# A change to a kernel

A Trainium2 kernel in raw Bass. Each change is traced through the code before it is run; then its result is given, and at the end why.

## The inputs

From the reference program:

~~~python
kernel_name = 'mk_flamingo_gated_d1_seqx_r8_338a50'
~~~

The reference program's inputs, by name, type and shape:

~~~text
x: float32 [128, 64, 128]
ctx_1024: float32 [128, 64, 128]
mask_1x1xSxS2_ff0: float32 [1, 1, 64, 64]
mask_BxS2_ik0: int32 [128, 64]
g_xattn: float32 [1]
g_ffn: float32 [1]
L0_xattn_Wq: float32 [128, 128]
L0_xattn_bq: float32 [128]
L0_xattn_Wk: float32 [128, 128]
L0_xattn_bk: float32 [128]
L0_xattn_Wv: float32 [128, 128]
L0_xattn_bv: float32 [128]
L0_xattn_Wo: float32 [128, 128]
L0_xattn_bo: float32 [128]
L0_ffn_router_w: float32 [128, 8]
L0_ffn_router_b: float32 [8]
L0_ffn_w1: float32 [8, 128, 512]
L0_ffn_b1: float32 [8, 512]
L0_ffn_gate: float32 [8, 512]
L0_ffn_w2: float32 [8, 512, 128]
L0_ffn_b2: float32 [8, 128]
L0_ffn_sw1: float32 [128, 256]
L0_ffn_sb1: float32 [256]
L0_ffn_sgate: float32 [256]
L0_ffn_sw2: float32 [256, 128]
L0_ffn_sb2: float32 [128]
L0_ffn_shared_weight: float32 []
L0_ffn_ln_g: float32 [128]
L0_ffn_ln_b: float32 [128]
~~~

## The kernel

This version passes the check below. Parts that the changes do not touch are left out, as marked.

~~~python
from contextlib import ExitStack
import numpy as np
import concourse.bass as bass
from concourse import mybir
from concourse.alu_op_type import AluOpType as ALU
ACT = mybir.ActivationFunctionType
F32 = mybir.dt.float32
BF16 = mybir.dt.bfloat16
I32 = mybir.dt.int32
F32R = mybir.dt.float32r
X = mybir.AxisListType.X
P = 128
D = 128
H = 16
DK = D // H
# ... lines 16 to 18 left out
E = 8
F = 512
FS = 256
QT = 4
QW = QT * D
VS = 48
ROW = D + 2
SL = 256
# ... lines 27 to 34 left out
C_JM = C_TRI + P
# ... lines 36 to 40 left out
def split(ve, done, high, low, x):
    sem, then = done
    ve.tensor_copy(high, x).then_inc(sem, 1)
    then()
    ve.tensor_tensor(low, x, high.bitcast(F32), ALU.subtract).then_inc(sem, 1)
def product(pe, out, a, b):
    (ah, al), (bh, bl) = a, b
    pe.matmul(out, ah, bh, start=True, stop=False)
    pe.matmul(out, ah, bl, start=False, stop=False)
    return pe.matmul(out, al, bh, start=False, stop=True)
# ... lines 51 to 65 left out
def bass_kernel(nc, a, out):
    NT = a["x"].shape[0] // 2
    TOK = NT * P
# ... lines 69 to 77 left out
def wait_alone(eng, s, value, passed):
    eng.wait_ge(s, value)
    eng.sem_inc(passed, 1)
def tools(nc, ctx):
    def sb(name, shape, dt=F32):
        return ctx.enter_context(nc.sbuf_tensor(name, shape, dt))
    def sem(name):
        return ctx.enter_context(nc.semaphore(name))
# ... lines 86 to 88 left out
def shared_memory(nc, ctx, NT):
    sb, sem = tools(nc, ctx)
    m = Shared()
    m.x_all = sb("x_all", [P, NT * D])
    m.xn2T = sb("xn2T", [P, NT * D])
    m.weight = sb("weight", [P, NT, 2])
    m.cst = sb("cst", [P, C_TOKEN + NT + steps_listed(NT)])
    m.gates = sb("gates", [P, 4])
    m.count = sb("count", [P, E])
# ... lines 98 to 100 left out
    m.sw1 = sb("sw1", [P, FS])
    m.sw2 = sb("sw2", [P, FS // P, D])
    m.scols = sb("scols", [P, 3, FS // P])
    m.sb2_row = sb("sb2_row", [P, D])
    m.ln_row = sb("ln_row", [P, 2, D])
    m.shared_in = sem("shared_in")
    m.banks = [ctx.enter_context(nc.psum_tensor(f"bank{i}", [P, 512], F32)) for i in range(8)]
# ... lines 108 to 113 left out
def attention(nc, a, NT, lists, m):
    NQ = NT // QT
    x_all, xn2T, weight, cst, gates, count = m.x_all, m.xn2T, m.weight, m.cst, m.gates, m.count
    xn2, slots, scattered, banks = m.xn2, m.slots, m.scattered, m.banks
# ... lines 118 to 120 left out
    with ExitStack() as ctx:
        sb, sem = tools(nc, ctx)
# ... lines 123 to 139 left out
        keep = sb("keep", [P, QW])
# ... lines 141 to 200 left out
        def need(eng, s, item, per=1, k=None, total=NT, apart=False):
# ... lines 202 to 207 left out
            if apart and not isinstance(item, int):
                wait_alone(eng, s, item * per + k, passed)
            else:
                eng.wait_ge(s, item * per + k)
# ... lines 212 to 225 left out
        block = ctx.enter_context(nc.Block())
        @block.sync
        def _(sp):
            sp.dma_start(cst[:, :], a["consts"]).then_inc(const_in, 16)
            for t, n in ((w_att, "w_att"), (srcm, "src_mask"), (router, "router"), (cols[:, 0:3], "b_att")):
                sp.dma_start(t if n == "b_att" else t[:], a[n]).then_inc(const_in, 16)
            sp.dma_start(bo_tmp[:, :], a["bo"].unsqueeze(0).broadcast_to([P, D])).then_inc(const_in, 16)
            sp.dma_start(gates[:, 0:3], a["gates"].unsqueeze(0).broadcast_to([P, 3])).then_inc(const_in, 16)
            def load(q, par):
                need(sp, cT_done, q - 2, total=NQ)
                need(sp, mask_ready, q - 2, total=NQ)
                need(sp, keep_ready, q - 2, total=NQ)
                rows = bass.ds(q * QW, QW)
                done = quad_in[par]
                sp.dma_start(x_all[:, cols_of(q * QT, QT)].rearrange("p (t d) -> p t d", t=QT),
                             x_rows[rows, :].rearrange("(t p) d -> p t d", p=P)).then_inc(done, 16)
                sp.dma_start(ctx_in[:, par, :].rearrange("p (t d) -> p t d", t=QT),
                             c_rows[rows, :].rearrange("(t p) d -> p t d", p=P)).then_inc(done, 16)
                pads = pad_mask[bass.ds(q * 2 * QT, 2 * QT), :]
                for b in range(2):
                    src = pads.rearrange("(t b) k -> b t k", b=2)[b:b + 1].broadcast_to([S, QT, S])
                    sp.dma_start(pad_q[b * S:(b + 1) * S, par], src).then_inc(done, 16)
                sp.dma_start(pad_k[:, par].rearrange("p (b k) -> p b k", k=S),
                             pads.unsqueeze(0).broadcast_to([P, 2 * QT, S])).then_inc(done, 16)
            load(0, 0)
            load(1, 1)
            if NQ // 2 > 1:
                with sp.Fori(1, NQ // 2) as j:
                    load(j * 2, 0)
                    load(j * 2 + 1, 1)
            sp.dma_start(m.sw1[:, :], a["sw1"]).then_inc(m.shared_in, 16)
            for i, n in enumerate(("sgate", "sb1")):
                sp.dma_start(m.scols[:, i, :], a[n]).then_inc(m.shared_in, 16)
            sp.dma_start(m.sw2[:, :, :], a["sw2"].rearrange("(c f) d -> f c d", f=P)).then_inc(m.shared_in, 16)
            sp.dma_start(m.sb2_row[:, :], a["sb2"].unsqueeze(0).broadcast_to([P, D])).then_inc(m.shared_in, 16)
            for i, n in enumerate(("ln_g", "ln_b")):
                sp.dma_start(m.ln_row[:, i, :], a[n].unsqueeze(0).broadcast_to([P, D])).then_inc(m.shared_in, 16)
        LOADS = 5
        CONSTS = 16 * 7
        def quad_loaded(eng, j, par, dq, apart=False):
# ... lines 266 to 269 left out
        def _(pe):
# ... lines 271 to 390 left out
        def _(ve):
            ve.wait_ge(const_in, CONSTS)
            ve.tensor_copy(tri_bf[:, :], cst[:, C_TRI:C_TRI + P]).then_inc(setup_dve, 1)
            ve.tensor_copy(count[:, :], cst[:, C_BASE:C_BASE + E]).then_inc(setup_dve, 1)
            ve.tensor_scalar(cols[:, 3:4], cols[:, 0:1], float(DK) ** -0.5, None, ALU.mult).then_inc(setup_dve, 1)
            ve.tensor_copy(bv_mat[:, :], cols[:, 2:3].broadcast_to([P, P])).then_inc(setup_dve, 1)
            ve.wait_ge(setup_pe, 1)
            ve.wait_ge(setup_act, 1)
            ve.tensor_tensor(bo_tmp[:, :], att_ps[:, 0:D], bo_tmp[:, :], ALU.add).then_inc(setup_dve, 1)
            ve.wait_ge(setup_dve, 5)
            ve.tensor_scalar(bo_row[:, :], bo_tmp[:, :], gates[:, 0:1], None, ALU.mult).then_inc(setup_dve, 1)
# ... lines 402 to 406 left out
            ve.tensor_scalar(gates[:, 2:3], gates[:, 2:3], 1.0, None, ALU.add).then_inc(setup_dve, 1)
            ve.wait_ge(setup_dve, 10)
            ve.reciprocal(gates[:, 2:3], gates[:, 2:3]).then_inc(setup_dve, 1)
# ... lines 410 to 425 left out
            def add_mask(n, u, par, q, h):
# ... lines 427 to 430 left out
                ve.tensor_tensor(prob[:, u, h * 512:(h + 1) * 512].rearrange("p (h k) -> p h k", k=S),
                                 sc_ps[h][:, :].rearrange("p (h k) -> p h k", k=S),
                                 mask[:, par, u, :].unsqueeze(1).broadcast_to([P, H // 2, S]),
                                 ALU.add).then_inc(masked, 1)
# ... lines 435 to 438 left out
            def add_out(n, u, q):
                need(ve, wo_done, n)
                need(ve, xb_ready, q, total=NQ)
                xs = x_all[:, cols_of(n)]
                ve.scalar_tensor_tensor(out=xs, in0=out_ps[:, 0:D], scalar=gates[:, 0:1], in1=xs,
                                        op0=ALU.mult, op1=ALU.add).then_inc(x2_ready, 1)
            def out_stats(n, u):
                need(ve, x2_ready, n, apart=True)
                ve.bn_stats(st2[:, u, :], x_all[:, cols_of(n)]).then_inc(stats2, 1)
            def in_stats(j, par, q, dq):
                quad_loaded(ve, j, par, dq, apart=True)
                for t in range(QT):
                    ve.bn_stats(st1[:, t, :], x_all[:, cols_of((q + dq) * QT + t)]).then_inc(stats1, 1)
# ... lines 452 to 519 left out
            def route_b(i, q, par):
# ... lines 521 to 528 left out
                elif i == 1:
                    ve.tensor_scalar(s2, p2, 1.0, None, ALU.add).then_inc(rb_step, 1)
                elif i == 2:
                    need(ve, pref_copied, q, per=2, k=1, total=NQ)
                    ve.tensor_tensor(count[:, :], out_ps[:, P + QT * E:P + (QT + 1) * E], count[:, :],
                                     ALU.add).then_inc(pref_copied, 1)
# ... lines 535 to 540 left out
                elif i == 5:
# ... lines 542 to 546 left out
                    ve.tensor_reduce(slotf[:, :, 1], rt[:, 1], X, ALU.add).then_inc(rb_step, 1)
# ... lines 548 to 554 left out
            def keys(q):
# ... lines 556 to 558 left out
                ve.scalar_tensor_tensor(out=kT[:, :], in0=fb_ps[:, :], scalar=cols[:, 1:2], in1=keep[:, :],
                                        op0=ALU.add, op1=ALU.mult).then_inc(kT_ready, 1)
# ... lines 561 to 608 left out
        def _(ac):
            ac.wait_ge(const_in, CONSTS)
            ac.activation(gates[:, 0:2], gates[:, 0:2], ACT.Tanh).then_inc(setup_act, 1)
            ac.activation(gates[:, 2:3], gates[:, 2:3], ACT.Exp, scale=-1.0).then_inc(setup_act, 1)
            ac.wait_ge(setup_dve, 9)
            ac.wait_ge(setup_pool, 3)
            def step(j):
                for v in range(2 * QT):
# ... lines 617 to 619 left out
                    if u == 3 and exists(q + 2, NQ):
                        need(ac, ln_step, q + 2, per=LN_STEPS, total=NQ + 4)
                        need(ac, xT_done, q + 1, total=NQ)
                        for t in range(QT):
                            ac.activation(xn[:, t * P:(t + 1) * P], x_all[:, cols_of((q + 2) * QT + t)], ACT.Identity,
                                          bias=ln_s[:, t:t + 1], scale=ln_r[:, t:t + 1]).then_inc(xn_ready, 1)
# ... lines 626 to 647 left out
                    if u == 1 and exists(q - 2, NQ):
                        need(ac, ln_step, q + 2, per=LN_STEPS, total=NQ + 4)
                        need(ac, scattered[par], j - 2, per=16 * 2 * QT, total=NQ // 2)
                        for t in range(QT):
                            ac.activation(xn2[:, par, t, 0:D], x_all[:, cols_of((q - 2) * QT + t)], ACT.Identity,
                                          bias=ln_s[:, QT + t:QT + t + 1], scale=ln_r[:, QT + t:QT + t + 1])\
                              .then_inc(xn2_ready, 1)
                    if u == 1 and exists(q + 1, NQ):
                        need(ac, q_done, q + 1, total=NQ)
                        for g in range(NG):
                            r = slice(32 * g, 32 * g + 32)
                            ac.activation(qg[r, 1 - par, g, :], fa_ps[r, :], ACT.Identity, bias=cols[r, 3:4],
                                          scale=float(DK) ** -0.5).then_inc(q_ready, 1)
                    if u == 2 and exists(q - 2, NQ):
                        need(ac, lg_done, q - 2, total=NQ)
                        ac.activation(LT[:, :], fb_ps[:, 0:P], ACT.Identity, bias=rb).then_inc(LT_ready, 1)
                        ac.dma_start(xn2T[:, cols_of((q - 2) * QT, QT)], x2T[:, par, :]).then_inc(x2T_kept[par], 16)
                    if u == 2 and exists(q + 1, NQ):
                        need(ac, kT_ready, q + 1, total=NQ)
                        for i in range(HG):
                            dst = kbd[:, 1 - par, :, i, :]
                            ac.activation(dst, kT[:, :].rearrange("p (b k) -> p b k", k=S), ACT.Copy,
                                          scale=cst[:, C_JM + i:C_JM + i + 1]).then_inc(k_ready, 1)
# ... lines 671 to 682 left out
        def _(po):
            po.memset(qg[:, :, :, :], 0.0).then_inc(setup_pool, 1)
            po.memset(vb[:, :, :, :, :], 0.0).then_inc(setup_pool, 1)
            po.memset(ones_bf[:, :], 1.0).then_inc(setup_pool, 1)
            po.memset(head_ones[:, :], 0.0).then_inc(setup_pool, 1)
            po.wait_ge(setup_pool, 4)
            for c in range(2):
                po.memset(head_ones[c * S:(c + 1) * S, 16 + DK * c:16 + DK * c + DK], 1.0).then_inc(setup_pool, 1)
            po.wait_ge(setup_pool, 6)
            po.wait_ge(const_in, CONSTS)
            po.wait_ge(setup_dve, 9)
# ... lines 694 to 696 left out
            def step(j):
                for v in range(2 * QT):
# ... lines 699 to 701 left out
                    if exists(n, NT):
                        need(po, maxed, n)
                        ps = prob[:, u, :].rearrange("p (h k) -> p h k", k=S)
                        po.tensor_tensor(ps, ps, mx[:, u, :].unsqueeze(2).broadcast_to([P, H, S]),
                                         ALU.subtract).then_inc(subbed, 1)
                    if u == 0 and exists(q + 1, NQ):
                        p2 = quad_loaded(po, j, par, 1)
                        need(po, kT_ready, q, total=NQ, apart=True)
                        po.tensor_scalar(keep[:, :], pad_k[:, p2, :], 0, 0.0, ALU.is_equal, ALU.is_equal).then_inc(keep_ready, 1)
                        po.tensor_scalar(mask[:, p2], pad_q[:, p2], 0, NEG, ALU.is_equal, ALU.mult).then_inc(mask_tmp, 1)
                        need(po, mask_tmp, q + 1, total=NQ)
                        po.tensor_tensor(mask[:, p2], mask[:, p2], srcm[:, :].unsqueeze(1).broadcast_to([P, QT, S]),
                                         ALU.add).then_inc(mask_ready, 1)
                        need(po, xn_ready, q + 1, per=QT, total=NQ, apart=True)
                        xs = x_all[:, cols_of((q + 1) * QT, QT)].rearrange("p (t d) -> p t d", t=QT)
                        po.tensor_tensor(xs, xs, bo_row[:, :].unsqueeze(1).broadcast_to([P, QT, D]),
                                         ALU.add).then_inc(xb_ready, 1)
# ... lines 719 to 721 left out
                        scatter(q - 3, 1 - par, range(2, 5))
                    if u == 3 and exists(q - 3, NQ - 2):
                        scatter(q - 3, 1 - par, range(5, 8))
            loop(po, step, J0, J1)
def experts(nc, a, NT, REGION, lists, results, m):
# ... lines 727 to 742 stand in the diff
        b1g_c = sb("b1g_c", [P, FC, E])
        b2_row = sb("b2_row", [P, E, D])
        pad_rows = sb("pad_rows", [P, E + 1, 2, ROW])
        tf = sb("tf", [P, 4, E])
        trips = sb("trips", [P, E], I32)
# ... lines 748 to 754 left out
        meta = sb("meta", [P, 2, 2, 2])
        b2_now = sb("b2_now", [P, 2, D])
        destf = sb("destf", [P, 2, 2])
        dest = sb("dest", [P, 2, 2, 1], I32)
        rT = sb("rT", [P, 2, 2, SL])
# ... lines 760 to 787 stand in the diff
            return eng.value_load(expert_of[0:1, bass.ds(t, 1)], min_val=0, max_val=E - 1)
        block = ctx.enter_context(nc.Block())
        @block.sync
        def _(sp):
            sp.dma_start(gate_c[:, :, :], a["gate"]).then_inc(biases_in, 16)
            sp.dma_start(b1g_c[:, :, :], a["b1"]).then_inc(biases_in, 16)
            sp.dma_start(b2_row[:, :, 0:D], a["b2"].unsqueeze(0).broadcast_to([P, E, D])).then_inc(biases_in, 16)
            sp.wait_ge(table_ready, 1)
            sp.wait_ge(pads_ready, 2)
            for e in range(E):
                at = sp.value_load(ends[0:1, e:e + 1], min_val=e * REGION, max_val=e * REGION + TOK)
                sp.dma_start(lists[bass.ds(at, SL), :].rearrange("(t p) d -> p t d", p=P), pad_rows[:, e])\
                  .then_inc(pads_in, 16)
            for i in range(3):
                sp.dma_start(lists[E * REGION + i * SL:E * REGION + (i + 1) * SL, :]
                             .rearrange("(t p) d -> p t d", p=P), pad_rows[:, E]).then_inc(pads_in, 16)
            sp.wait_ge(pads_in, 16 * (E + 3))
            for i in range(2):
                sp.wait_ge(m.scattered[i], 16 * 2 * QT * (NQ // 2))
            def load(t, par, wait=True):
                at = sp.value_load(row_of[0:1, bass.ds(t, 1)], min_val=0, max_val=E * REGION + 2 * SL)
                if wait:
                    sp.wait_ge(turned, t - 1)
                    sp.wait_ge(meta_read, t - 1)
                sp.dma_start(rows[:, par], lists[bass.ds(at, SL), :].rearrange("(t p) d -> p t d", p=P))\
                  .then_inc(rows_in[par], 16)
            load(0, 0, False)
            load(1, 1, False)
            iterations(sp, lambda t, par, i: load(t + 2, par))
            n = sp.value_load(pairs[0:1, 0:1], min_val=TOK // SL, max_val=(T - 3) // 2)
            for i in range(2):
                wait_apart(sp, rows_in[i], n * 16 + 16)
                wait_apart(sp, sent[i], n * 32)
# ... lines 821 to 855 stand in the diff
                    pe.wait_ge(rT_ready, t * 2 - 2)
                for h in range(2):
                    last = pe.transpose(t_ps[par][:, h * P:(h + 1) * P], rows[:, par, h, 0:D], ident)
                last.then_inc(turned, 1)
            def first_layer(t, par):
                pe.wait_ge(rT_ready, t * 2 + 2)
                pe.wait_ge(w1_ready, t + 1)
                if not isinstance(t, int) or t >= 2:
                    pe.wait_ge(gelued, (t - 1) * FC)
                for c in range(FC):
                    last = product(pe, h_ps[par][c // 2][:, (c % 2) * SL:(c % 2 + 1) * SL],
                                   [w1_now[:, par, i, c * P:(c + 1) * P].bitcast(F32R) for i in range(2)],
                                   [rT[:, par, i, :].bitcast(F32R) for i in range(2)])
                    if c % 2:
                        last.then_inc(h_done, 1)
            def second_layer(t, par, e):
                if not isinstance(t, int) or t >= 2:
                    pe.wait_ge(y_ready, t - 1)
                for h in range(2):
                    for c in range(FC):
                        if h == 0:
                            pe.wait_ge(gelued, t * FC + c + 1)
                        last = pe.matmul(y_ps[par][:, h * D:(h + 1) * D], hT[:, par, c, h * P:(h + 1) * P],
                                      w2[:, bass.ds(e, 1), c, :].rearrange("p a d -> p (a d)"),
                                      start=(c == 0), stop=(c == FC - 1))
# ... lines 881 to 891 stand in the diff
                second_layer(t, par, expert(pe, t))
            iterations(pe, body)
# ... lines 894 to 917 stand in the diff
                if not isinstance(t, int) or t >= 2:
                    ac.wait_ge(y_done, t - 1)
                for c in range(FC):
                    if c == 2:
                        if not isinstance(t, int) or t >= 2:
                            ac.wait_ge(y_ready, t - 1)
                        ac.activation(b2_now[:, par, :], b2_row[:, bass.ds(e, 1), :].rearrange("p a d -> p (a d)"),
                                      ACT.Copy).then_inc(b2_ready, 1)
                    if c % 2 == 0:
                        ac.wait_ge(h_done, t * HB + c // 2 + 1)
                    ac.activation(hT[:, par, c, :], h_ps[par][c // 2][:, (c % 2) * SL:(c % 2 + 1) * SL], ACT.Gelu,
                                  bias=b1g_c[:, c, bass.ds(e, 1)], scale=gate_c[:, c, bass.ds(e, 1)])\
                      .then_inc(gelued, 1)
            iterations(ac, body)
# ... lines 932 to 952 stand in the diff
              .then_inc(shared_scaled, 1)
            steps = [0]
            def then(ins):
                steps[0] += 1
                ins.then_inc(plan_step, 1)
                ve.wait_ge(plan_step, steps[0])
            n, cum, gap = tf[:, 0], tf[:, 1], tf[:, 2]
            def table(part):
                if part == 0:
                    then(ve.tensor_tensor(n, count[:, :], cst[:, C_BASE:C_BASE + E], ALU.subtract))
                    then(ve.tensor_scalar(n, n, float(SL - 1), None, ALU.add))
                    then(ve.tensor_copy(trips[:, :], n))
                    then(ve.tensor_scalar(trips[:, :], trips[:, :], SL.bit_length() - 1, None,
                                          ALU.logical_shift_right))
                    then(ve.tensor_copy(cum, trips[:, :]))
                    then(ve.tensor_scalar(gap, cum, -float(SL), float(REGION), ALU.mult, ALU.add))
                elif part == 1:
                    for e in range(1, E):
                        then(ve.tensor_tensor(cum[:, e:e + 1], cum[:, e - 1:e], cum[:, e:e + 1], ALU.add))
                elif part == 2:
                    then(ve.tensor_tensor(begun[:, :, :],
                                          cst[:, C_TOKEN + NT:C_TOKEN + NT + T].unsqueeze(2).broadcast_to([P, T, E]),
                                          cum.unsqueeze(1).broadcast_to([P, T, E]), ALU.is_ge))
                    then(ve.tensor_reduce(step_f[:, 0], begun[:, :, :], X, ALU.add))
                    then(ve.tensor_scalar(expert_of[:, :], step_f[:, 0], float(E - 1), None, ALU.min))
                else:
                    then(ve.tensor_tensor(begun[:, :, :], begun[:, :, :], gap.unsqueeze(1).broadcast_to([P, T, E]),
                                          ALU.mult))
                    then(ve.tensor_reduce(step_f[:, 1], begun[:, :, :], X, ALU.add))
                    then(ve.scalar_tensor_tensor(out=row_of[:, :], in0=cst[:, C_TOKEN + NT:C_TOKEN + NT + T],
                                                 scalar=float(SL), in1=step_f[:, 1], op0=ALU.mult, op1=ALU.add))
                    then(ve.tensor_scalar(tf[:, 3, 0:1], cum[:, E - 1:E], 1.0, None, ALU.add))
# ... lines 985 to 1010 stand in the diff
                if not isinstance(t, int) or t >= 2:
                    ve.wait_ge(dest_ready, t - 1)
                ve.tensor_copy(meta[:, par], rows[:, par, :, D:ROW]).then_inc(meta_read, 1)
            def take_rows(t, par):
                ve.wait_ge(turned, t + 1)
                if not isinstance(t, int) or t >= 2:
                    ve.wait_ge(h_done, (t - 1) * HB)
                split(ve, (rT_ready, lambda: ve.wait_ge(rT_ready, t * 2 + 1)), rT[:, par, 0, :].bitcast(F32R),
                      rT[:, par, 1, :].bitcast(F32R), t_ps[par][:, 0:SL])
            def take_weights(t, par):
                e = expert(ve, t)
                if not isinstance(t, int) or t >= 2:
                    wait_apart(ve, h_done, (t - 1) * HB)
                ve.tensor_copy(w1_now[:, par, :, :].rearrange("p i f -> p (i f)").bitcast(F32R),
                               w1[:, bass.ds(e, 1), :, :].rearrange("p a i f -> p (a i f)").bitcast(F32R))\
                  .then_inc(w1_ready, 1)
            def take_dest(t, par, i):
                wait_apart(ve, meta_read, t + 1)
                ve.tensor_scalar(destf[:, par], meta[:, par, :, 0], step_f[:, 0, bass.ds(t, 1)], -float(TOK),
                                 ALU.is_equal, ALU.mult).then_inc(destf_ready, 1)
                if not isinstance(i, int) or i >= 1:
                    ve.wait_ge(sent[par], i * 32)
                wait_apart(ve, destf_ready, t + 1)
                ve.tensor_tensor(dest[:, par, :, 0], destf[:, par], meta[:, par, :, 1], ALU.add).then_inc(dest_ready, 1)
            ve.wait_ge(table_ready, 1)
# ... lines 1036 to 1042 stand in the diff
            take_weights(2, 0)
            def body(t, par, i):
                take_rows(t + 2, par)
                take_weights(t + 3, 1 - par)
                take_dest(t, par, i)
                ve.wait_ge(b2_ready, t + 1)
                ve.wait_ge(y_done, t + 1)
# ... lines 1050 to 1056 stand in the diff
                scatter_rows(po, lists, m, par, range(2 * QT))
            po.memset(pad_rows[:, :, :, :], 0.0).then_inc(pads_ready, 1)
            po.wait_ge(pads_ready, 1)
            po.memset(pad_rows[:, :, :, D:D + 1], -1.0)
            for e in range(E + 1):
                for h in range(2):
# ... lines 1063 to 1075 stand in the diff
                wait_apart(po, y_ready, t + 1)
                for h in range(2):
                    po.indirect_dma_start(results[:, :], bass.IndirectOffsetOnAxis(ap=dest[:, par, h, :], axis=0),
                                          y[:, par, h, :], None).then_inc(sent[par], 16)
            iterations(po, body)
def combine(nc, a, NT, results, out, m):
    GT = 2 * QT
    GW = GT * D
# ... lines 1084 to 1090 stand in the diff
        yin = sb("yin", [P, 2, 2, GT, D])
        second = sb("second", [P, 2, GT, D])
        acc = sb("acc", [P, 3, GT, D])
        normed = sb("normed", [P, 2, GT, D])
        st = sb("st", [P, 2, GT, 6])
        mv = sb("mv3", [P, GT, 2])
        tmp = sb("tmp", [P, 3, GT])
# ... lines 1098 to 1103 stand in the diff
        stored = [sem(f"stored{i}") for i in range(2)]
        N_STEPS = 14
        A_STEPS = GT + 1
        block = ctx.enter_context(nc.Block())
        def parts(g):
            return [(0, GT)] if g < NGR - 1 else [(0, H), (H, GT)]
        @block.sync
        def _(sp):
            def load(g):
                if g >= 2:
                    sp.wait_ge(acc_step, (g - 1) * A_STEPS)
                for k in range(2):
                    sp.dma_start(yin[:, g % 2, k], results[g * GW + k * TOK:g * GW + k * TOK + GW, :]
# ... lines 1117 to 1122 stand in the diff
                if t == 0:
# ... lines 1124 to 1132 stand in the diff
                ve.wait_ge(acc_step, g * A_STEPS + GT)
                ve.tensor_tensor(acc[:, g % 3], acc[:, g % 3], second[:, g % 2], ALU.add).then_inc(acc_step, 1)
            def stats(g, t):
                if t == 0:
                    ve.wait_ge(acc_step, g * A_STEPS + A_STEPS)
                ve.bn_stats(st[:, g % 2, t, :], acc[:, g % 3, t, :]).then_inc(stat_step, 1)
            def norm(i, g):
# ... lines 1140 to 1144 left out
                if i == 0:
                    if g >= 2:
                        ve.wait_ge(scaled, (g - 1) * GT)
                    ve.wait_ge(stat_step, g * GT + GT)
                    for t in range(GT):
                        ins = ve.bn_aggr(mv[:, t, :], st[:, par, t, :])
                elif i == 1:
                    ins = ve.tensor_scalar(v, mv[:, :, 1], EPS, None, ALU.add)
# ... lines 1153 to 1166 left out
            def finish(g):
                for i, (lo, hi) in enumerate(parts(g)):
                    ve.wait_ge(scaled, g * GT + hi)
# ... lines 1170 to 1175 left out
                    ve.tensor_tensor(res[:, g % 2, lo:hi], res[:, g % 2, lo:hi],
                                     x_all[:, (g * GT + lo) * D:(g * GT + hi) * D].rearrange("p (t d) -> p t d", d=D),
                                     ALU.add).then_inc(res_step, 1)
# ... lines 1179 to 1190 left out
            for i in range(N_STEPS):
                norm(i, NGR - 1)
            finish(NGR - 2)
            finish(NGR - 1)
        @block.scalar
        def _(ac):
            def weigh(g):
                ac.wait_ge(y_in[g % 2], (g // 2) * 32 + 32)
                if g >= 2:
                    ac.wait_ge(acc_step, (g - 1) * A_STEPS)
                for t in range(GT):
                    ac.activation(second[:, g % 2, t, :], yin[:, g % 2, 1, t, :], ACT.Copy,
                                  scale=weight[:, g * GT + t, 1:2]).then_inc(weighed, 1)
            def scale(g):
                ac.wait_ge(n_step, g * N_STEPS + N_STEPS)
                if g >= 2:
                    ac.wait_ge(res_step, (g - 1) * 2)
                for t in range(GT):
                    ac.activation(normed[:, g % 2, t, :], acc[:, g % 3, t, :], ACT.Identity, bias=rr[:, g % 2, 1, t:t + 1],
                                  scale=rr[:, g % 2, 0, t:t + 1]).then_inc(scaled, 1)
            def store(g):
                for i, (lo, hi) in enumerate(parts(g)):
# ... lines 1213 to 1221 stand in the diff
                if g + 2 < NGR:
                    weigh(g + 2)
            store(NGR - 1)
            for i in range(2):
                ac.wait_ge(stored[i], 8 * NGR + 16 * i)
def build_inputs(inputs):
# ... lines 1228 to 1235 left out
    f32["gates"] = np.concatenate([g["g_xattn"], g["g_ffn"], g["L0_ffn_shared_weight"].reshape(1)])
# ... lines 1237 to 1241 left out
    for n in ("w1", "b1", "gate", "w2", "b2", "sw1", "sb1", "sgate", "sw2", "sb2", "ln_g", "ln_b"):
# ... lines 1243 to 1260 left out
~~~

## The check

Each version is built for the chip and then run in the instruction-level simulator with its race detector on. The run must end, and the outputs must be finite and agree with the reference within bounds. A version can fail by a data race, a semaphore race, a deadlock, NaN or inf, wrong values, a read of memory that it has not written, or a refusal by the build. The simulator fills memory that was never written with NaN and refuses most reads of bytes that still belong to an earlier tile.

## Change 1, to the kernel above

~~~diff
--- before.py
+++ after.py
@@ -727,16 +727,12 @@
     TOK = NT * P
     NQ = NT // QT
     FC = F // P
-    SC = FS // P
     HB = FC * SL // 512
     T = steps_listed(NT)
-    xn2T, cst, gates, count, banks = m.xn2T, m.cst, m.gates, m.count, m.banks
-    sw1, sw2, scols, sb2_row, shared_in = m.sw1, m.sw2, m.scols, m.sb2_row, m.shared_in
+    cst, gates, count, banks = m.cst, m.gates, m.count, m.banks
+    sw2, scols, sb2_row, shared_in = m.sw2, m.scols, m.sb2_row, m.shared_in
     with ExitStack() as ctx:
         sb, sem = tools(nc, ctx)
-        hs = sb("hs", [P, 2, SC, QW])
-        sw1_hl = sb("sw1_hl", [P, 2, FS])
-        xs_hl = sb("xs_hl", [P, 2, 2, QW])
         w1 = sb("w1", [P, E, 2, F])
         w2 = sb("w2", [P, E, FC, D])
         gate_c = sb("gate_c", [P, FC, E])
@@ -760,28 +756,29 @@
         w1_now = sb("w1_now", [P, 2, 2, F])
         hT = sb("hT", [P, 2, FC, SL])
         y = sb("y", [P, 2, 2, D])
-        sh_ps, sy_ps = [banks[0:2], banks[2:4]], banks[4:6]
         h_ps, y_ps, t_ps = [banks[0:2], banks[2:4]], banks[4:6], banks[6:8]
-        biases_in, w1_in, w2_in = sem("biases_in"), sem("w1_in"), sem("w2_in")
+        biases_in, w2_in = sem("biases_in"), sem("w2_in")
+        w1_in = [sem(f"w1_in{i}") for i in range(2)]
         shared_scaled, biases_ready = sem("shared_scaled"), sem("biases_ready")
-        sh_done, sh_gelued, sy_done, kept = (sem(n) for n in ("sh_done", "sh_gelued", "sy_done", "kept"))
         plan_step, pads_ready, pads_in, table_ready = (sem(n) for n in ("plan_step", "pads_ready", "pads_in", "table_ready"))
         rows_in = [sem(f"rows_in{i}") for i in range(2)]
         meta_read, turned, rT_ready = (sem(n) for n in ("meta_read", "rows_turned", "rT_ready"))
         h_done, gelued, y_done, y_ready = (sem(n) for n in ("h_done", "gelued", "y_done", "y_ready"))
         destf_ready, dest_ready, w1_ready, b2_ready = (sem(n) for n in ("destf_ready", "dest_ready", "w1_ready", "b2_ready"))
-        w_split, sw1_split, xs_split = sem("w_split"), sem("sw1_split"), sem("xs_split")
+        w_split = sem("w_split")
         sent = [sem(f"sent{i}") for i in range(2)]
-        biased = sem("biased")
         passed = sem("e_passed")
         SHARED_IN = 16 * 7
+        HEAD = 8
+        assert HEAD // 2 < TOK // SL
         def wait_apart(eng, s, value):
             wait_alone(eng, s, value, passed)
-        def iterations(eng, body):
+        def iterations(eng, body, head=1):
             n = eng.value_load(pairs[0:1, 0:1], min_val=TOK // SL, max_val=(T - 3) // 2)
-            body(0, 0, 0)
-            body(1, 1, 0)
-            with eng.Fori(1, n) as i:
+            for i in range(head):
+                body(i * 2, 0, i)
+                body(i * 2 + 1, 1, i)
+            with eng.Fori(head, n) as i:
                 body(i * 2, 0, i)
                 body(i * 2 + 1, 1, i)
         def expert(eng, t):
@@ -821,35 +818,6 @@
         @block.tensor
         def _(pe):
             ident = cst[:, C_ID:C_ID + P]
-            def hidden(q, par):
-                for c in range(SC):
-                    if not isinstance(q, int) or q >= 2:
-                        pe.wait_ge(sh_gelued, (q - 2) * SC + c + 1)
-                    if c == 0:
-                        pe.wait_ge(xs_split, q * 2 + 2)
-                    product(pe, sh_ps[par][c][:, :],
-                            [sw1_hl[:, i, c * P:(c + 1) * P].bitcast(F32R) for i in range(2)],
-                            [xs_hl[:, par, i, :].bitcast(F32R) for i in range(2)]).then_inc(sh_done, 1)
-            def second(q, par):
-                pe.wait_ge(sh_gelued, q * SC + SC)
-                if not isinstance(q, int) or q >= 2:
-                    pe.wait_ge(kept, q - 1)
-                for t in range(QT):
-                    for c in range(SC):
-                        last = pe.matmul(sy_ps[par][:, t * D:(t + 1) * D], hs[:, par, c, t * P:(t + 1) * P],
-                                      sw2[:, c, :], start=(c == 0), stop=(c == SC - 1))
-                last.then_inc(sy_done, 1)
-            pe.wait_ge(shared_in, SHARED_IN)
-            pe.wait_ge(sw1_split, 2)
-            hidden(0, 0)
-            hidden(1, 1)
-            pe.wait_ge(shared_scaled, 3)
-            second(0, 0)
-            with pe.Fori(1, NQ // 2) as j:
-                hidden(j * 2, 0)
-                second(j * 2 - 1, 1)
-                hidden(j * 2 + 1, 1)
-                second(j * 2, 0)
             def turn(t, par, i):
                 pe.wait_ge(rows_in[par], i * 16 + 16)
                 if not isinstance(t, int) or t >= 2:
@@ -881,11 +849,8 @@
                 last.then_inc(y_done, 1)
             for t in range(2):
                 turn(t, t, 0)
-            second(NQ - 1, 1)
-            pe.wait_ge(sh_gelued, NQ * SC)
             first_layer(0, 0)
             pe.wait_ge(w2_in, 32)
-            pe.wait_ge(kept, NQ)
             def body(t, par, i):
                 first_layer(t + 1, 1 - par)
                 turn(t + 2, par, i + 1)
@@ -894,24 +859,11 @@
         @block.scalar
         def _(ac):
             halves = [slice(k * E // 2, (k + 1) * E // 2) for k in range(2)]
-            for es in halves:
-                ac.dma_start(w1[:, es, 1, :], a["w1"][es].rearrange("e d f -> d e f")).then_inc(w1_in, 16)
+            for k, es in enumerate(halves):
+                ac.dma_start(w1[:, es, 1, :], a["w1"][es].rearrange("e d f -> d e f")).then_inc(w1_in[k], 16)
             for es in halves:
                 ac.dma_start(w2[:, es], a["w2"][es].rearrange("e (c f) d -> f e c d", f=P)).then_inc(w2_in, 16)
-            ac.wait_ge(shared_scaled, 1)
-            def shared_gelu(q, par):
-                for c in range(SC):
-                    if c == 0 and (not isinstance(q, int) or q >= 2):
-                        ac.wait_ge(sy_done, q - 1)
-                    ac.wait_ge(sh_done, q * SC + c + 1)
-                    ac.activation(hs[:, par, c, :], sh_ps[par][c][:, :], ACT.Gelu, bias=scols[:, 2, c:c + 1],
-                                  scale=scols[:, 0, c:c + 1]).then_inc(sh_gelued, 1)
-            shared_gelu(0, 0)
-            shared_gelu(1, 1)
-            with ac.Fori(1, NQ // 2) as j:
-                shared_gelu(j * 2, 0)
-                shared_gelu(j * 2 + 1, 1)
-            ac.wait_ge(biases_ready, 1)
+            ac.wait_ge(biases_ready, 2)
             ac.wait_ge(table_ready, 1)
             def body(t, par, i):
                 e = expert(ac, t)
@@ -932,21 +884,7 @@
         @block.vector
         def _(ve):
             ve.wait_ge(shared_in, SHARED_IN)
-            def split_tokens(q, par):
-                if not isinstance(q, int) or q >= 2:
-                    wait_apart(ve, sh_done, (q - 1) * SC)
-                split(ve, (xs_split, lambda: wait_apart(ve, xs_split, q * 2 + 1)), xs_hl[:, par, 0, :].bitcast(F32R),
-                      xs_hl[:, par, 1, :].bitcast(F32R), xn2T[:, bass.ds(q * QW, QW)])
-            def keep(q, par):
-                ve.wait_ge(sy_done, q + 1)
-                out = xn2T[:, bass.ds(q * QW, QW)].rearrange("p (t d) -> p t d", d=D)
-                ve.tensor_tensor(out, sy_ps[par][:, :].rearrange("p (t d) -> p t d", d=D),
-                                 sb2_row[:, :].unsqueeze(1).broadcast_to([P, QT, D]), ALU.add).then_inc(kept, 1)
-            split(ve, (sw1_split, lambda: ve.wait_ge(sw1_split, 1)), sw1_hl[:, 0, :].bitcast(F32R),
-                  sw1_hl[:, 1, :].bitcast(F32R), sw1[:, :])
-            split_tokens(0, 0)
             ve.tensor_tensor(scols[:, 2, :], scols[:, 0, :], scols[:, 1, :], ALU.mult).then_inc(shared_scaled, 1)
-            split_tokens(1, 1)
             ve.tensor_scalar(sw2[:, :, :], sw2[:, :, :], gates[:, 2:3], None, ALU.mult).then_inc(shared_scaled, 1)
             ve.tensor_scalar(sb2_row[:, :], sb2_row[:, :], gates[:, 2:3], None, ALU.mult).then_inc(shared_scaled, 1)
             ve.tensor_scalar(m.ln_row[:, :, :], m.ln_row[:, :, :], gates[:, 1:2], None, ALU.mult)\
@@ -985,26 +923,17 @@
                     then(ve.tensor_copy(pairs[:, :], tf[:, 3, 0:1]))
                     then(ve.tensor_scalar(pairs[:, :], pairs[:, :], 1, None, ALU.logical_shift_right))
                     ve.tensor_copy(ends[:, :], count[:, :]).then_inc(table_ready, 1)
-            for q in range(4):
-                table(q)
-                split_tokens(q + 2, q % 2)
-                keep(q, q % 2)
+            for part in range(4):
+                table(part)
             ve.wait_ge(biases_in, 48)
             ve.tensor_tensor(b1g_c[:, :, :], b1g_c[:, :, :], gate_c[:, :, :], ALU.mult).then_inc(biases_ready, 1)
-            first = max(4, NQ - 2 - E)
-            for q in range(4, first):
-                split_tokens(q + 2, q % 2)
-                keep(q, q % 2)
-            ve.wait_ge(w1_in, 32)
-            es = 0
-            for q in range(first, NQ - 1):
-                if q + 2 < NQ:
-                    split_tokens(q + 2, q % 2)
-                keep(q, q % 2)
-                while es < E and (q == NQ - 2 or es * (NQ - 2 - first) < E * (q + 1 - first)):
-                    split(ve, (w_split, lambda: ve.wait_ge(w_split, es * 2 + 1)), w1[:, es, 0, :].bitcast(F32R),
-                          w1[:, es, 1, :].bitcast(F32R), w1[:, es, 1, :])
-                    es += 1
+            ve.wait_ge(shared_scaled, 4)
+            ve.tensor_tensor(b2_row[:, :, :], b2_row[:, :, :], sb2_row[:, :].unsqueeze(1).broadcast_to([P, E, D]),
+                             ALU.add).then_inc(biases_ready, 1)
+            for es in range(E):
+                ve.wait_ge(w1_in[2 * es // E], 16)
+                split(ve, (w_split, lambda: ve.wait_ge(w_split, es * 2 + 1)), w1[:, es, 0, :].bitcast(F32R),
+                      w1[:, es, 1, :].bitcast(F32R), w1[:, es, 1, :])
             ve.wait_ge(w_split, 2 * E)
             def take_meta(t, par, i):
                 ve.wait_ge(rows_in[par], i * 16 + 16)
@@ -1036,7 +965,6 @@
             take_weights(0, 0)
             take_rows(0, 0)
             take_weights(1, 1)
-            keep(NQ - 1, 1)
             for t in range(2):
                 take_meta(t, t, 0)
             take_rows(1, 1)
@@ -1050,7 +978,13 @@
                 ve.tensor_tensor(y[:, par], y_ps[par][:, 0:2 * D].rearrange("p (h d) -> p h d", d=D),
                                  b2_now[:, par, 0:D].unsqueeze(1).broadcast_to([P, 2, D]), ALU.add).then_inc(y_ready, 1)
                 take_meta(t + 2, par, i + 1)
-            iterations(ve, body)
+                if isinstance(t, int) and t < HEAD:
+                    for q in range(t * NQ // HEAD, (t + 1) * NQ // HEAD):
+                        add_bias(q)
+            def add_bias(q):
+                xs = m.x_all[:, q * QW:(q + 1) * QW].rearrange("p (t d) -> p t d", t=QT)
+                ve.tensor_tensor(xs, xs, m.ln_row[:, 1, :].unsqueeze(1).broadcast_to([P, QT, D]), ALU.add)
+            iterations(ve, body, HEAD // 2)
         @block.gpsimd
         def _(po):
             for par in range(2):
@@ -1063,13 +997,6 @@
                     last = po.tensor_scalar(pad_rows[:, e, h, D + 1:ROW], cst[:, C_PART:C_PART + 1],
                                             float(2 * TOK + e * SL + h * P), None, ALU.add)
             last.then_inc(pads_ready, 1)
-            po.wait_ge(shared_scaled, 4)
-            def add_bias(q):
-                xs = m.x_all[:, bass.ds(q * QW, QW)].rearrange("p (t d) -> p t d", t=QT)
-                po.tensor_tensor(xs, xs, m.ln_row[:, 1, :].unsqueeze(1).broadcast_to([P, QT, D]), ALU.add)\
-                  .then_inc(biased, 1)
-            with po.Fori(0, NQ) as q:
-                add_bias(q)
             po.wait_ge(table_ready, 1)
             def body(t, par, i):
                 po.wait_ge(dest_ready, t + 1)
@@ -1084,7 +1011,9 @@
     H = GT // 2
     NGR = NT // GT
     TOK = NT * P
-    x_all, shared, weight, ln_row = m.x_all, m.xn2T, m.weight, m.ln_row
+    SC = FS // P
+    x_all, xn2T, weight, ln_row = m.x_all, m.xn2T, m.weight, m.ln_row
+    sw1, sw2, scols, banks = m.sw1, m.sw2, m.scols, m.banks
     out_rows = out.rearrange("b s d -> (b s) d")
     with ExitStack() as ctx:
         sb, sem = tools(nc, ctx)
@@ -1098,6 +1027,9 @@
         tmi = sb("tmi", [P, GT], I32)
         rr = sb("rr", [P, 2, 2, GT])
         res = sb("res", [P, 2, GT, D])
+        hs = sb("hs", [P, 2, SC, QW])
+        sh_ps, sy_ps = [banks[0:2], banks[2:4]], banks[4:8]
+        sh_done, sh_gelued, sy_done = (sem("c_" + n) for n in ("sh_done", "sh_gelued", "sy_done"))
         y_in = [sem(f"y_in{i}") for i in range(2)]
         weighed, acc_step, stat_step, n_step, scaled, res_step = (
             sem("c_" + n) for n in ("weighed", "acc_step", "stat_step", "n_step", "scaled", "res_step"))
@@ -1117,6 +1049,28 @@
                                  .rearrange("(t p) d -> p t d", p=P)).then_inc(y_in[g % 2], 16)
             for g in range(NGR):
                 load(g)
+        @block.tensor
+        def _(pe):
+            def hidden(q):
+                for c in range(SC):
+                    if q >= 2:
+                        pe.wait_ge(sh_gelued, (q - 2) * SC + c + 1)
+                    pe.matmul(sh_ps[q % 2][c][:, :], sw1[:, c * P:(c + 1) * P], xn2T[:, q * QW:(q + 1) * QW],
+                              start=True, stop=True).then_inc(sh_done, 1)
+            def shared(q):
+                pe.wait_ge(sh_gelued, q * SC + SC)
+                if q >= 4:
+                    pe.wait_ge(acc_step, (q - 4) // 2 * A_STEPS + (q % 2 + 1) * QT)
+                for t in range(QT):
+                    for c in range(SC):
+                        last = pe.matmul(sy_ps[q % 4][:, t * D:(t + 1) * D], hs[:, q % 2, c, t * P:(t + 1) * P],
+                                         sw2[:, c, :], start=(c == 0), stop=(c == SC - 1))
+                last.then_inc(sy_done, 1)
+            hidden(0)
+            for q in range(NGR * 2):
+                if q + 1 < NGR * 2:
+                    hidden(q + 1)
+                shared(q)
         @block.vector
         def _(ve):
             def share(g, t):
@@ -1124,9 +1078,11 @@
                     ve.wait_ge(y_in[g % 2], (g // 2) * 32 + 32)
                     if g >= 3:
                         ve.wait_ge(scaled, (g - 2) * GT)
+                if t % QT == 0:
+                    ve.wait_ge(sy_done, g * 2 + t // QT + 1)
                 ve.scalar_tensor_tensor(out=acc[:, g % 3, t, :], in0=yin[:, g % 2, 0, t, :],
                                         scalar=weight[:, g * GT + t, 0:1],
-                                        in1=shared[:, (g * GT + t) * D:(g * GT + t + 1) * D],
+                                        in1=sy_ps[(g * 2 + t // QT) % 4][:, t % QT * D:(t % QT + 1) * D],
                                         op0=ALU.mult, op1=ALU.add).then_inc(acc_step, 1)
             def add_second(g):
                 ve.wait_ge(weighed, g * GT + GT)
@@ -1213,9 +1169,21 @@
                     ac.wait_ge(res_step, g * 2 + 2 * i + 2)
                     ac.dma_start(out_rows[g * GW + lo * P:g * GW + hi * P, :].rearrange("(t p) d -> p t d", p=P),
                                  res[:, g % 2, lo:hi]).then_inc(stored[g % 2], 16)
-            weigh(0)
-            weigh(1)
+            def gelu(q):
+                if q >= 2:
+                    ac.wait_ge(sy_done, q - 1)
+                for c in range(SC):
+                    ac.wait_ge(sh_done, q * SC + c + 1)
+                    ac.activation(hs[:, q % 2, c, :], sh_ps[q % 2][c][:, :], ACT.Gelu, bias=scols[:, 2, c:c + 1],
+                                  scale=scols[:, 0, c:c + 1]).then_inc(sh_gelued, 1)
+            for g in range(2):
+                gelu(g * 2)
+                gelu(g * 2 + 1)
+                weigh(g)
             for g in range(NGR):
+                if g + 2 < NGR:
+                    gelu(g * 2 + 4)
+                    gelu(g * 2 + 5)
                 scale(g)
                 if g >= 1:
                     store(g - 1)
~~~

### Trace

1. Inventory, in diff order.
 - `experts` header: drops `SC`, `xn2T`, `sw1`, `hs`, `sw1_hl`, `xs_hl`.
 - Semaphores: `w1_in` becomes a pair; `sh_done`, `sh_gelued`, `sy_done`, `kept`, `sw1_split`, `xs_split`, `biased` go. `HEAD = 8`, and `iterations` takes `head`.
 - PE in `experts`: the shared-expert matmuls go, with waits on `sh_gelued` and `kept`.
 - ACT in `experts`: `shared_gelu` goes; the wait becomes `biases_ready` 2.
 - DVE in `experts`: token splitting and `keep` go. `b2_row += sb2_row` arrives; the `w1` splits become one loop; `add_bias` moves here from Pool.
 - `combine`: new `hs`, banks 0-3 as `sh_ps`, 4-7 as `sy_ps`, three semaphores, a PE program, a PSUM operand in `share`, and `gelu` on ACT.

2. `w1_in`. Each half has one DMA adding 16 to its own semaphore. `ve.wait_ge(w1_in[2 * es // E], 16)` gives index 0 for es 0..3 and 1 for es 4..7. The full 16 of a DMA's own semaphore means all its data landed, as the Trainium skill states on its DMA page. The split of `w1[:, es, 1, :]` in place reads x for `high`, waits `es * 2 + 1`, then writes `low`. `w_split` 2E is awaited before `take_weights(0, 0)`. Closed.

3. Bias fold. `biases_in` gets three DMAs, 48, awaited before `b1g_c`; `b2_row` is among the three. `shared_scaled` is raised for `scols`, `sw2`, `sb2_row` and `ln_row`, so `ve.wait_ge(shared_scaled, 4)` covers the scaled `sb2_row`. `biases_ready` then reaches 2, and ACT waits 2 before `b2_now` is copied. The operands are SBUF, shapes [P, E, D] against a broadcast of [P, D]. Ordering closes.

4. Is the fold the same arithmetic? Before, `sb2_row` was added once per token by `keep`. Now it is in each y row, and `combine` forms w0·y0 + w1·y1. That adds (w0 + w1)·sb2, equal only when the two weights sum to 1. The lines that write `weight` are left out. Two weights per token fit a normalised top-two router, but nothing printed proves it. This stays a residual doubt, not a finding.

5. `iterations(ve, body, HEAD // 2)`. DVE unrolls i = 0..3, t = 0..7, then `Fori(4, n)`. The assert gives 4 < TOK // SL, and n has that minimum, so no step runs that the others skip. With integer t = 5, i = 2: `take_rows(7, 1)` waits `turned` 8, `h_done` 6·HB and `rT_ready` 15; the symbolic body would give the same numbers. `take_dest` waits `sent[1]` 64. Other engines keep head 1, with the same step sequence.

6. Do the extra `value_load`s exhaust registers? DVE now has 3 + 8 + 2 expert loads and n, 14. SP in the same block has 8 `ends`, 2 + 4 `row_of`, and n twice, 16. So the new count is below one already built on another engine.

7. `add_bias` on DVE. It is defined after `body` but before `iterations` calls it. For t 0..7 the ranges `t * NQ // HEAD` to `(t + 1) * NQ // HEAD` tile 0..NQ exactly, once each. `ln_row` is scaled under `shared_scaled` 4, which DVE has waited. No printed line in `experts` touches `x_all` otherwise. It has no increment, and its reader `finish` is in the next block; the old Pool version's `biased` had no printed waiter either, so the ordering already came from the block boundary. Both inputs and output start at partition 0, hence one quadrant.

8. Removed waits in `experts`. `kept` and `sh_gelued` protected banks 0-5 from overlap with `h_ps` and `y_ps`. Nothing of the shared expert now uses those banks there. Pool's wait on `shared_scaled` served only `add_bias`. ACT's dropped `shared_scaled` 1 served only `scols`. Each wait leaves with its user.

9. Operands of the new PE code. `hidden` multiplies `sw1` slices [128, 128] by `xn2T[:, q * QW : ...]` [128, 512], all F32, into one full bank each. `xn2T` is no longer overwritten by `keep`, so it still holds the transposed tokens. `sw1` came in under `shared_in` 112, awaited by DVE in `experts`; the seven DMAs agree. `scols[:, 2, :]` and `sw2` were scaled there too. `xn2T`'s final DMA wait is in omitted attention lines; the old `experts` read it even earlier. Plain F32 in place of three F32R products matches the second layer's existing form.

10. Hidden banks. `hidden(q)` waits `sh_gelued` (q-2)·2 + c + 1. For q = 2, c = 0 that is 1: gelu(0, 0) has read bank 0. For c = 1 it is 2. `gelu(q)` waits `sh_done` 2q + c + 1. `hs[:, q % 2]` is rewritten only after `sy_done` q-1, meaning shared(q-2) is complete. MATMULs complete in program order, as the Trainium skill's TensorE page states, so the count on the last matmul covers the bank.

11. Output banks. shared(4) writes bank 4 and waits `acc_step` 0·9 + 4: share(0, 0..3) has read it. q = 5 waits 8 for bank 5; q = 6 waits 9 + 4 = 13; q = 7 waits 17. These need `add_second(g)` between share(g) and share(g+1); its own wait of g·9 + 8 and the `stats` wait of g·9 + 9 fix that order. The reader waits `sy_done` 2g + t // 4 + 1, so it starts after the whole bank. Within a bank four groups run one after another; `start` of group t clears bits but not the finished data of group t-1, as the Trainium skill's PSUM page says. `share` has one PSUM tensor input, `in1`, beside SBUF `in0` and a pointer scalar; legal on DVE.

12. Deadlock over the new ACT order? ACT runs gelu 0, 1, weigh 0, gelu 2, 3, weigh 1, then at g: gelu 2g+4, 2g+5, scale(g), store(g-1), weigh(g+2). PE runs h0, h1, s0, h2, s1, h3, s2, h4, s3 and so on.
 - gelu(4) needs s2 and h4; s2 needs gelu(2), h4 needs gelu(2). Both are earlier.
 - gelu(6), at g = 1, needs s4, which needs gelu(4) and share(0, 0..3). Nothing there needs scale(1).
 - share(3) needs gelu(6), gelu(7), placed after scale(0), weigh(2). But add_second(2), ahead of share(3) by step 11, already needs weigh(2). So no edge is tighter than the old ones.
 - Last: at g = NGR-3, gelu reaches 2·NGR - 1, the final hidden. PE has NGR·2 quads. Closed.

13. Space. `hs` adds 8 KiB in `combine`. Its listed large buffers are yin 16, second 8, acc 12, normed 8, res 8 KiB: 60 with `hs`. `experts` alone holds w1 32, w2 16, pad_rows 9 and more in its own scope, which shrank. No limit is approached.

14. Weighing. The riskiest new access is PE overwriting a `sy_ps` bank that `share` still reads; `pe.wait_ge(acc_step, (q - 4) // 2 * A_STEPS + (q % 2 + 1) * QT)` closes it. The bias fold remains, resting on weights that sum to one in lines not printed. No fault was established, so the version is expected to pass.

Verdict before the run: it passes the check (chance of passing: 83 in 100).

### Result

The version passed the check. It also gave the right result on a Trainium2 chip.

## Why change 1 passed

A near version failed with a semaphore race:

~~~text
SemaphoreRace: DVE (I-7434) waits for semaphore $157 w1_in >= 16, which can be met by Activation (I-7117) (incremented it to 16) and also by Activation (I-7118) (incremented it to 32): on hardware the wait may pass after either.
~~~

From that version to this one:

~~~diff
--- before.py
+++ after.py
@@ -758,5 +758,6 @@
         y = sb("y", [P, 2, 2, D])
         h_ps, y_ps, t_ps = [banks[0:2], banks[2:4]], banks[4:6], banks[6:8]
-        biases_in, w1_in, w2_in = sem("biases_in"), sem("w1_in"), sem("w2_in")
+        biases_in, w2_in = sem("biases_in"), sem("w2_in")
+        w1_in = [sem(f"w1_in{i}") for i in range(2)]
         shared_scaled, biases_ready = sem("shared_scaled"), sem("biases_ready")
         plan_step, pads_ready, pads_in, table_ready = (sem(n) for n in ("plan_step", "pads_ready", "pads_in", "table_ready"))
@@ -859,6 +860,6 @@
         def _(ac):
             halves = [slice(k * E // 2, (k + 1) * E // 2) for k in range(2)]
-            for es in halves:
-                ac.dma_start(w1[:, es, 1, :], a["w1"][es].rearrange("e d f -> d e f")).then_inc(w1_in, 16)
+            for k, es in enumerate(halves):
+                ac.dma_start(w1[:, es, 1, :], a["w1"][es].rearrange("e d f -> d e f")).then_inc(w1_in[k], 16)
             for es in halves:
                 ac.dma_start(w2[:, es], a["w2"][es].rearrange("e (c f) d -> f e c d", f=P)).then_inc(w2_in, 16)
@@ -931,5 +932,5 @@
                              ALU.add).then_inc(biases_ready, 1)
             for es in range(E):
-                ve.wait_ge(w1_in, 16 + 16 * (2 * es // E))
+                ve.wait_ge(w1_in[2 * es // E], 16)
                 split(ve, (w_split, lambda: ve.wait_ge(w_split, es * 2 + 1)), w1[:, es, 0, :].bitcast(F32R),
                       w1[:, es, 1, :].bitcast(F32R), w1[:, es, 1, :])
~~~

The near version broke at the load of `w1`. The kernel before the change used one `w1_in` for both half loads but waited `ve.wait_ge(w1_in, 32)`, which only both DMAs together can meet. The new loop starts splitting after the first half, so it needs to know which half has landed.

The near version asked the shared count: `ve.wait_ge(w1_in, 16 + 16 * (2 * es // E))`. For es 0 to 3 that is 16. The message says this wait can be met by Activation (I-7117) "and also by" Activation (I-7118). These are the two half loads of the Activation loop: the message names the semaphore `w1_in`, and no other printed line increments it. A wait for 16 therefore does not say that the first half is in.

This version has `w1_in = [sem(f"w1_in{i}") for i in range(2)]`, increments `w1_in[k]` and waits `ve.wait_ge(w1_in[2 * es // E], 16)`. Each semaphore gets a single DMA, so 16 has one meaning. The deciding rule comes from the message; the Trainium skill's DMA page agrees: two DMAs in flight on one semaphore can fill each other's count, so each in-flight slot takes its own.

What the near version does on a chip: not run. This version was right on one.

The trace in hindsight. The forecast was right. Step 2 decided it: each half "adding 16 to its own semaphore", index 0 for es 0 to 3 and 1 for es 4 to 7. It did not single this out; step 14 named the `sy_ps` overwrite as riskiest, which steps 10 to 12 close (waits 4, 8, 13, 17 recount). Step 11 claims too much in one place: the waits of g·9 + 8 and g·9 + 9 do not "fix that order", since a `wait_ge` also passes at a higher count, which increments of `share(g+1)` could supply. They only fit that order; the calls that set it on the Vector engine stand in left-out lines.

Step 4 rested on left-out lines that write `weight`. The passing values fit two weights that sum to one, and settle that doubt for the check's inputs. Steps 7 and 9 also leaned on what the unprinted lines do with `x_all` and `xn2T`; no race was reported.

To carry over. When a wait for all of several DMAs on one semaphore is split into earlier waits for each, check that every DMA has its own semaphore, or that each DMA a wait does not count is ordered after that wait or after the increments it counts, since without such an order a partial count does not say which one landed.
